# A change to a kernel

A Trainium2 kernel in raw Bass. Each change is traced through the code before it is run; then its result is given, and at the end why.

## The inputs

The reference program's inputs, by name, type and shape:

~~~text
x: float32 [8, 256, 128]
ctx_1024: float32 [8, 512, 128]
L0_attn_Wq: float32 [128, 128]
L0_attn_bq: float32 [128]
L0_attn_Wk: float32 [128, 128]
L0_attn_bk: float32 [128]
L0_attn_Wv: float32 [128, 128]
L0_attn_bv: float32 [128]
L0_attn_Wo: float32 [128, 128]
L0_attn_bo: float32 [128]
L0_xattn_Wq: float32 [128, 128]
L0_xattn_bq: float32 [128]
L0_xattn_Wk: float32 [128, 128]
L0_xattn_bk: float32 [128]
L0_xattn_Wv: float32 [128, 128]
L0_xattn_bv: float32 [128]
L0_xattn_Wo: float32 [128, 128]
L0_xattn_bo: float32 [128]
L0_ffn_router_w: float32 [8, 128]
L0_ffn_gate_w: float32 [8, 352, 128]
L0_ffn_up_w: float32 [8, 352, 128]
L0_ffn_down_w: float32 [8, 128, 352]
~~~

## The kernel

This version passes the check below. Parts that the changes do not touch are left out, as marked.

~~~python
from contextlib import ExitStack
import concourse.bass as bass
from concourse import mybir
F32 = mybir.dt.float32
F32R = mybir.dt.float32r
BF16 = mybir.dt.bfloat16
I32 = mybir.dt.int32
U32 = mybir.dt.uint32
ALU = mybir.AluOpType
ACT = mybir.ActivationFunctionType
AX = mybir.AxisListType
P = 128
LN_EPS = 1e-5
H, E = 16, 8
G, J = 4, 4
SCALE = 1.0 / float(E) ** 0.5
CEILING = 30.0
CH = 16
END = ("y2", "x2T", "lg", "ct")
PROJ = ("q2", "k2", "v2", "nq", "nk")
SELF = ("qk1", "v1", "s1", "p1T", "y1", "x1T")
SLOTS = {0: (("q2", "X"),), 1: (("k2", "Y"),), 2: (("qk1", "X"),), 3: (("v2", "Y"), ("worst", "Y")), 4: (("v1", "X"),),
         5: (("s1", "Y"),), 6: (("y2", "X"),), 7: (("p1T", "Y"),), 8: (("nq", "X"),), 9: (("y1", "Y"),), 10: (("x2T", "X"),),
         11: (("nk", "Y"),), 12: (("lg", "X"),), 13: (("x1T", "Y"),), 14: (("ct", "X"),)}
ORDER = tuple(s for n in range(CH) for s in SLOTS.get(n, ()))
BANK = dict(ORDER)
SLOT = {step: n for n, steps in SLOTS.items() for step, _ in steps}
ASIDE = {"aT": 5, "x2": 8, "x1": 11, "outputs": 15}
LOOP = (2, 6)
def parts(i, B):
    return ((END if 1 <= i <= B else ()) + (PROJ if 0 <= i + 1 < B else ()) + (SELF if 0 <= i + 2 < B else ())
            + (("worst",) if i == B else ()))
def fill_numbers(B):
    at, count = {}, {"X": 0, "Y": 0}
    for i in range(-2, B + 1):
        for step, bank in ORDER:
            if step in parts(i, B):
                count[bank] += 1
                at[step, i] = count[bank]
    return at
def wait_apart(eng, w, sem, count):
    if isinstance(count, int):
        eng.wait_ge(sem, count)
        return
    eng.compute_val(count)
    eng.wait_ge(w["sem"], w["n"])
    eng.wait_ge(sem, count)
def routing_buffers(sb):
    QT, NE = 2, 8
    r = {n: sb(n, [P, QT, NE]) for n in ("rank", "position", "mine")}
    r["chosen"] = sb("chosen", [P, QT, NE], BF16)
    r.update({n: sb(n, [P, QT]) for n in ("top", "first", "slot_f")})
    r["slot"] = sb("slot", [P, QT], U32)
    return r
def choose(V, link, r, route, logits):
    QT, NE = r["rank"].shape[1:]
    link(V.tensor_reduce(r["top"][:], logits, AX.X, ALU.max))
    for n in range(QT):
        last = V.scalar_tensor_tensor(r["rank"][:, n], logits[:, n], r["top"][:, n:n + 1], route["rank"], ALU.is_equal, ALU.mult)
    link(last)
    link(V.tensor_reduce(r["first"][:], r["rank"][:], AX.X, ALU.max))
    return V.tensor_tensor(r["chosen"][:], r["rank"][:], r["first"][:].unsqueeze(2).broadcast_to([P, QT, NE]), ALU.is_equal)
def count_chosen(mm, bank, r, w):
    NE = r["rank"].shape[2]
    first, second = r["chosen"][:, 0], r["chosen"][:, 1]
    earlier, ones = w["counting"][:, 0], w["counting"][:, 1]
    mm(bank[:, 0:NE], earlier, first)
    mm(bank[:, NE:2 * NE], earlier, second, True, False)
    mm(bank[:, NE:2 * NE], ones, first, False, True)
    mm(bank[:, 2 * NE:3 * NE], ones, first, True, False)
    return mm(bank[:, 2 * NE:3 * NE], ones, second, False, True)
def place_chosen(V, link, r, w, counts):
    QT, NE = r["rank"].shape[1:]
    link(V.tensor_tensor(r["position"][:], counts[:, 0:QT * NE].rearrange("p (t e) -> p t e", t=QT),
                         w["next_slot"][:].unsqueeze(1).broadcast_to([P, QT, NE]), ALU.add))
    link(V.tensor_tensor(w["next_slot"][:], w["next_slot"][:], counts[:, QT * NE:(QT + 1) * NE], ALU.add))
    link(V.tensor_tensor(r["mine"][:], r["position"][:], r["chosen"][:], ALU.mult))
    link(V.tensor_reduce(r["slot_f"][:], r["mine"][:], AX.X, ALU.add))
    return V.tensor_copy(r["slot"][:], r["slot_f"][:])
def list_buffers(sb, NE, NT):
    NS = NT + NE - 1
    r = {n: sb(n, [P, NE]) for n in ("tokens", "tiles", "ends", "before", "jump")}
    r.update({n: sb(n, [P, NS, NE]) for n in ("past", "jumps")})
    r.update({n: sb(n, [P, NS]) for n in ("expert_f", "jumped", "tile_f")})
    r["over"] = sb("over", [P, NE, NT])
    r["ahead"] = sb("ahead", [P, NE + 1])
    r["expert"] = sb("expert", [P, NS], I32)
    r["tile_at"] = sb("tile_at", [P, NS], I32)
    r["next_slot"] = sb("next_slot_int", [1, NE], I32)
    return r
def list_tiles(V, link, w):
    r, c = w["list"], w["route_consts"]
    NS, NE = r["past"].shape[1:]
    NT = r["over"].shape[2]
# ... lines 95 to 104 left out
    link(V.tensor_tensor(r["before"][:], r["tiles"][:], r["ends"][:], ALU.subtract))
# ... lines 106 to 111 left out
def fill_up(eng, w, experts_, filled_up):
    NE, NT = w["list"]["over"].shape[1:]
    for e in experts_:
        start = e * (NT + 1) * P
        row = eng.value_load(w["list"]["next_slot"][0:1, e:e + 1], min_val=start, max_val=start + NT * P)
        eng.dma_start(w["slots"][bass.ds(row, P)], w["empty"][:]).then_inc(filled_up, 16)
ROUTE_LINKS = 7
def attention(nc, ctx, w, io):
    B, S, D = io["x"].shape
    SC = io["ctxT"].shape[1] // B
    QT, KT = S // P, SC // P
    x_t = io["x"].rearrange("b (t p) d -> b p t d", p=P)
    at = fill_numbers(B)
    lo, hi = LOOP
    def number(step, i, back=0):
        if isinstance(i, int):
            return at[step, i - back]
        first = at[step, lo - back]
        each = at[step, lo + 1] - at[step, lo]
        return first + each * (i - lo)
# ... lines 132 to 135 left out
    def x1T_of(b):
        return w["x1T"][:, bass.ds(b, 1)].rearrange("p b s -> p (b s)")
    def sb(name, shape, dt=F32):
        return ctx.enter_context(nc.sbuf_tensor(name, shape, dt))
    def sem(name):
        return ctx.enter_context(nc.semaphore(name))
# ... lines 142 to 145 left out
    v1 = sb("v1", [P, QT, D])
# ... lines 147 to 165 left out
    kst = sb("kst", [P, 2, G, SC], F32R)
    qrep = sb("qrep", [P, G, S])
    qst = sb("qst", [P, 2, G, J, S], F32R)
    vaug = sb("vaug", [P, 2, KT, H, 32])
    NP2 = 4
    p2 = sb("p2", [P, NP2, J * S])
    oS = sb("oS", [P, G, S])
    oT = sb("oT", [P, 2, S])
    rden = sb("rden", [P, S])
    aT = sb("aT", [P, S])
    t2 = sb("t2", [P, QT, D])
    st2 = sb("st2", [P, QT, 6])
    mv2 = sb("mv2", [P, QT, 2])
    ve2 = sb("ve2", [P, QT])
    rstd2 = sb("rstd2", [P, QT])
    x2s = sb("x2s", [P, QT, D + 4])
    x2T = sb("x2T", [P, S])
    half = sb("half", [P, QT])
    warm = sb("warm_exp", [P, 1])
    r = routing_buffers(sb)
    qd = nc.dram_tensor("q_parts", [2, P, S], F32).ap()
    kd = nc.dram_tensor("k_parts", [2, P, SC], F32).ap()
    step_of_numbers = sb("step_of_numbers", [P, QT, 4], I32)
    od = nc.dram_tensor("outputs_and_sums", [2 * E, G, J, S], F32).ap()
    psS = ctx.enter_context(nc.psum_tensor("psS", [P, 2, J * S], F32))
    psO = ctx.enter_context(nc.psum_tensor("psO", [P, G, S], F32))
    psX = ctx.enter_context(nc.psum_tensor("psX", [P, 512], F32))
    psY = ctx.enter_context(nc.psum_tensor("psY", [P, 512], F32))
    ps = {"X": psX, "Y": psY}
    filled = {"X": sem("X_filled"), "Y": sem("Y_filled")}
    taken = {"X": sem("X_taken"), "Y": sem("Y_taken")}
    xT_in, xrow_in, ctx_in = sem("xT_in"), sem("xrow_in"), sem("ctx_in")
    xb_ready, rstd1_ready, x1b_ready, rstd2_ready = (
        sem(n) for n in ("xb_ready", "rstd1_ready", "x1b_ready", "rstd2_ready"))
    tokens_ready, routed, chosen_ready, slots_ready = (
        sem(n) for n in ("tokens_ready", "routed", "chosen_ready", "slots_ready"))
    next_ready, listed, filled_up = sem("next_slots_ready"), sem("listed"), sem("filled_up")
    half_set = sem("half_set")
    NE = w["next_slot"].shape[1]
    negmax_ready, shift_ready, rsum_ready = sem("negmax_ready"), sem("shift_ready"), sem("rsum_ready")
    t1_ready, st1_ready, mv1_ready, ve1_ready, x1_ready = (
        sem(n) for n in ("t1_ready", "st1_ready", "mv1_ready", "ve1_ready", "x1_ready"))
    t2_ready, st2_ready, mv2_ready, ve2_ready, x2_ready = (
        sem(n) for n in ("t2_ready", "st2_ready", "mv2_ready", "ve2_ready", "x2_ready"))
    qhigh_ready, khigh_ready, rden_ready = sem("qhigh_ready"), sem("khigh_ready"), sem("rden_ready")
    o_out, att_in, aT_ready = sem("outputs_out"), sem("outputs_in"), sem("aT_ready")
    bv_ready, wvo_done, wvo_ready = sem("bv_cols_ready"), sem("wvo_done"), sem("wvo_ready")
    norms_ready, worst_ready, worst_all_ready = sem("norm_products_ready"), sem("worst_ready"), sem("worst_of_all_ready")
    prod = sb("norm_products", [P, B])
    worst = sb("worst", [P, 1])
# ... lines 216 to 219 left out
    scores_done, probs_ready, pv_done, o_taken = (sem(n) for n in ("scores_done", "probs_ready", "pv_done", "o_taken"))
    block = ctx.enter_context(nc.Block())
    def rounds(eng, one):
        for i in range(-2, lo):
            one(i, i % 2, parts(i, B))
        with eng.Fori(0, (hi - lo) // 2) as r:
            for p in range(2):
                one(lo + p + 2 * r, p, parts(lo, B))
        for i in range(hi, B + 1):
            one(i, i % 2, parts(i, B))
    @block.sync
    def _(sp):
# ... lines 232 to 234 left out
        load_rows = lambda b: sp.dma_start(xrow[:], x_t[bass.ds(b, 1)].rearrange("b p t d -> p (b t) d")).then_inc(xrow_in, 16)
        load_ctx = lambda b: sp.dma_start(ctxb[:], io["ctxT"][:, bass.ds(b * SC, SC)]).then_inc(ctx_in, 16)
        load_x(0)
        load_rows(0)
        load_ctx(0)
        def one(i, p, steps):
            if "qk1" in steps and (not isinstance(i, int) or i > -2):
                sp.wait_ge(filled[BANK["v1"]], number("v1", i, 1))
                load_x(i + 2)
            if "y2" in steps:
                sp.wait_ge(o_taken, 2 * i)
                if not isinstance(i, int) or i > 1:
                    sp.wait_ge(att_in, 16 * (i - 1))
                for j in range(J):
                    sp.dma_start(od[:, :, j], oS[32 * j:32 * j + 2 * E]).then_inc(o_out, 16)
            if "qk1" in steps and (not isinstance(i, int) or i > -2):
                sp.wait_ge(xb_ready, i + 2)
                load_rows(i + 2)
            if isinstance(i, int) and i == 0:
# ... lines 254 to 256 left out
            if "k2" in steps:
                q = 1 - p
                for n in (number("k2", i), number("q2", i), 64 * (i + 1), 16 * (i + 2), CH * i, 64 * i, i - 1, number("v2", i)):
                    sp.compute_val(n)
                if not isinstance(i, int) or i >= 0:
                    sp.wait_ge(kst_in, 64 * (i + 1))
                    sp.wait_ge(qrep_in, 64 * (i + 1))
                sp.wait_ge(taken[BANK["q2"]], number("q2", i))
                sp.dma_start(qd.rearrange("c p s -> p c s"), qsplit[:].bitcast(F32)).then_inc(qd_in, 16)
                sp.wait_ge(taken[BANK["k2"]], number("k2", i))
                sp.dma_start(kd.rearrange("c p s -> p c s"), ksplit[:].bitcast(F32)).then_inc(kd_in, 16)
            if "y2" in steps:
                sp.wait_ge(o_out, 64 * i)
                if not isinstance(i, int) or i > 1:
                    sp.wait_ge(aT_ready, i - 1)
                sp.dma_start(oT[:], od.rearrange("(n e) g j s -> (e g j) n s", n=2)).then_inc(att_in, 16)
            if "k2" in steps:
                sp.wait_ge(qd_in, 16 * (i + 2))
                if not isinstance(i, int) or i >= 0:
                    sp.wait_ge(qst_ready, i + 1)
                for c in range(4):
# ... lines 278 to 285 left out
                if not isinstance(i, int) or i + 2 < B:
                    sp.wait_ge(filled[BANK["v2"]], number("v2", i))
                    load_ctx(i + 2)
        rounds(sp, one)
# ... lines 290 to 294 left out
    def _(pe):
        def mm(out_, l, r, start=True, stop=True, **k):
            return nc.tensor.matmul(out_, l, r, start=start, stop=stop, **k)
        def step(name, i, p):
            bank = ps[BANK[name]]
            fill = number(name, i)
            if not isinstance(fill, int) or fill > 1:
                pe.wait_ge(taken[BANK[name]], fill - 1)
            if name == "qk1":
                pe.wait_ge(xT_in, 16 * (i + 3))
# ... lines 305 to 308 left out
                    pe.wait_ge(w["sem"], w["n"])
# ... lines 310 to 315 left out
            elif name == "s1":
                pe.wait_ge(taken[BANK["qk1"]], number("qk1", i))
                for n in range(QT):
                    last = mm(bank[:, n * S:(n + 1) * S], qkT1[:, 0, n * P:(n + 1) * P], qkT1[:, 1, :])
# ... lines 320 to 324 left out
            elif name == "y1":
                pe.wait_ge(taken[BANK["v1"]], number("v1", i))
                for n in range(QT):
                    for kt in range(QT):
# ... lines 329 to 332 left out
                    last = nc.tensor.transpose(bank[:, n * P:(n + 1) * P], x1[:, n, :], w["ident"])
            elif name == "q2":
                pe.wait_ge(taken[BANK["x1T"]], number("x1T", i, 1))
                last = mm(bank[:, 0:S], w["wq2"][:], x1T_of(i + 1))
            elif name == "k2":
# ... lines 338 to 350 left out
            elif name == "y2":
                pe.wait_ge(aT_ready, i)
                for n in range(QT):
                    last = mm(bank[:, n * D:(n + 1) * D], aT[:, n * P:(n + 1) * P], w["wo2"][:])
            elif name == "x2T":
                pe.wait_ge(x2_ready, i)
                for n in range(QT):
                    last = nc.tensor.transpose(bank[:, n * P:(n + 1) * P], x2s[:, n, 0:D], w["ident"])
            elif name == "ct":
                pe.wait_ge(chosen_ready, i)
                last = count_chosen(mm, bank, r, w)
            elif name == "worst":
                pe.wait_ge(worst_ready, 1)
                last = nc.tensor.transpose(bank[0:1, 0:P], worst[:], w["ident"])
            else:
                pe.wait_ge(taken[BANK["x2T"]], number("x2T", i))
                for n in range(QT):
                    last = mm(bank[:, 8 * n:8 * n + 8], x2T[:, n * P:(n + 1) * P], w["router"][:])
            last.then_inc(filled[BANK[name]], 1)
        def scores(i, p, c):
            g, kt = c // KT, c % KT
            if c == 0:
                pe.wait_ge(kst_in, 64 * (i + 1))
                pe.wait_ge(qst_ready, i + 1)
            if c >= 2 or not isinstance(i, int) or i > 0:
                pe.wait_ge(probs_ready, CH * i + c - 1)
            for jj in range(J // 2):
                last = mm(psS[:, c % 2, jj * 2 * S:(jj + 1) * 2 * S], kst[:, p, g, kt * P:(kt + 1) * P],
                          qst[:, p, g, 2 * jj:2 * jj + 2, :])
            last.then_inc(scores_done, 1)
        def times_v(i, p, c):
            g, kt = c // KT, c % KT
            if c % 8 == 0 and (not isinstance(i, int) or i > 0):
                pe.wait_ge(o_taken, 2 * i - 1 + c // 8)
            pe.wait_ge(probs_ready, CH * i + c + 1)
            for j in range(J):
                last = mm(psO[32 * j:32 * j + 32, g, :], vaug[:, p, kt, G * g + j, :], p2[:, c % NP2, j * S:(j + 1) * S],
                          start=kt == 0, stop=kt == KT - 1, tile_position=(0, 32 * j), skip_group_check=True)
            last.then_inc(pv_done, 1)
# ... lines 390 to 407 left out
    def _(act):
        def one(i, p, steps):
            cross = not isinstance(i, int) or 0 <= i < B
            for c in range(CH):
# ... lines 412 to 417 left out
                if c == SLOT["qk1"] + 1 and "qk1" in steps:
                    bank = ps[BANK["qk1"]]
                    act.wait_ge(filled[BANK["qk1"]], number("qk1", i))
                    nc.scalar.activation(qkT1[:, 0, :], bank[:, 0:S], ACT.Identity, bias=w["bcol"][:, 0:1])
                    nc.scalar.activation(qkT1[:, 1, :], bank[:, S:2 * S], ACT.Identity,
                                         bias=w["bcol"][:, 1:2]).then_inc(taken[BANK["qk1"]], 1)
                    if isinstance(i, int) and i == -2:
                        act.wait_ge(wvo_done, 1)
                        nc.scalar.activation(wvo[:].rearrange("p n d -> p (n d)"), psO[:, 0, 0:2 * D], ACT.Identity).then_inc(wvo_ready, 1)
                if c == SLOT["s1"] + 1 and "s1" in steps:
                    act.wait_ge(shift_ready, i + 3)
                    for n in range(QT):
                        last = nc.scalar.activation(p1[:, n, :], ps[BANK["s1"]][:, n * S:(n + 1) * S], ACT.Exp, scale=SCALE,
                                                    bias=shift1[:, n:n + 1], accum_out=sum1[:, n:n + 1])
                    last.then_inc(taken[BANK["s1"]], 1)
        for dst, src in w["loads"]:
            act.dma_start(dst, src).then_inc(w["sem"], 16)
        act.wait_ge(half_set, 1)
        nc.scalar.activation(warm[:], half[:, 0:1], ACT.Exp)
        act.wait_ge(w["first_in"], 16 * len(w["first_loads"]))
# ... lines 438 to 442 left out
    def _(dve):
        V = nc.vector
        def read(name, i):
            dve.wait_ge(filled[BANK[name]], number(name, i))
            return ps[BANK[name]]
        def took(name, ins):
            ins.then_inc(taken[BANK[name]], 1)
        def split(name, i, dst, n, bias, high_ready):
            bank = read(name, i)
            V.tensor_scalar(dst[:, 0, :], bank[:, 0:n], bias, None, ALU.add).then_inc(high_ready, 1)
            dve.wait_ge(high_ready, i + 2)
            took(name, V.scalar_tensor_tensor(dst[:, 1, :], bank[:, 0:n], bias, dst[:, 0, :].bitcast(F32),
                                              ALU.add, ALU.subtract))
        def statistics(src, src_ready, st, st_ready, mv, mv_ready, ve, ve_ready, count):
            dve.wait_ge(src_ready, count)
            for n in range(QT):
                last = V.bn_stats(st[:, n, :], src[:, n, :])
            last.then_inc(st_ready, 1)
            wait_apart(dve, w, st_ready, count)
            for n in range(QT):
                last = V.bn_aggr(mv[:, n, :], st[:, n, :])
            last.then_inc(mv_ready, 1)
            dve.wait_ge(mv_ready, count)
            V.tensor_scalar(ve[:], mv[:, :, 1], LN_EPS, None, ALU.add).then_inc(ve_ready, 1)
        def outputs(half, count):
            dve.wait_ge(pv_done, count)
            V.tensor_copy(oS[:, 2 * half:2 * half + 2], psO[:, 2 * half:2 * half + 2]).then_inc(o_taken, 1)
        def step(name, i, p):
            if name == "k2":
# ... lines 472 to 497 left out
            elif name == "s1":
# ... lines 499 to 501 left out
                dve.wait_ge(negmax_ready, i + 3)
                V.tensor_scalar(shift1[:], negmax1[:], SCALE, None, ALU.mult).then_inc(shift_ready, 1)
            elif name == "nq":
                took(name, V.tensor_reduce(w["qnorm"][:, bass.ds(i + 1, 1)], read(name, i)[:, 0:S], AX.X, ALU.max))
            elif name == "nk":
                took(name, V.tensor_reduce(w["knorm"][:, bass.ds(i + 1, 1)], read(name, i)[:], AX.X, ALU.max))
            elif name == "p1T":
                bank = read(name, i)
                V.reciprocal(rsum1[:], sum1[:]).then_inc(rsum_ready, 1)
                took(name, V.tensor_copy(p1T[:].rearrange("p t d -> p (t d)"), bank[:]))
            elif name == "x2T":
# ... lines 513 to 515 left out
                dve.wait_ge(xb_ready, i + 3)
                dve.wait_ge(rsum_ready, i + 3)
                for n in range(QT):
                    last = V.scalar_tensor_tensor(t1[:, n, :], bank[:, n * D:(n + 1) * D], rsum1[:, n:n + 1], xb[:, n, :],
                                                  ALU.mult, ALU.add)
                last.then_inc(t1_ready, 1)
                dve.wait_ge(t1_ready, i + 3)
                dve.sem_inc(taken[BANK[name]], 1)
                statistics(t1, t1_ready, st1, st1_ready, mv1, mv1_ready, ve1, ve1_ready, i + 3)
            elif name == "worst":
                bank = read(name, i)
                V.tensor_reduce(worst_all[:], bank[0:1, 0:P], AX.X, ALU.max).then_inc(worst_all_ready, 1)
                dve.wait_ge(worst_all_ready, 1)
                dve.sem_inc(taken[BANK[name]], 1)
                V.tensor_scalar(w["unbounded"][:], worst_all[:], 0.98 * (CEILING / SCALE) ** 2, 0.0,
                                ALU.is_le, ALU.is_equal).then_inc(w["decided"], 1)
            elif name in ("lg", "ct"):
                links = [0 if name == "lg" else 3]
                def link(ins):
                    links[0] += 1
                    ins.then_inc(routed, 1)
                    dve.wait_ge(routed, ROUTE_LINKS * (i - 1) + links[0])
# ... lines 538 to 549 left out
        def x1b_of(b):
            return w["x1b"][:, bass.ds(b, 1)].rearrange("p b t d -> p (b t) d")
        def one(i, p, steps):
            cross = not isinstance(i, int) or 0 <= i < B
            if not isinstance(i, int) or i >= 1:
                outputs(1, CH * i)
            if isinstance(i, int) and i == B:
                V.tensor_tensor(prod[:], w["qnorm"][:], w["knorm"][:], ALU.mult).then_inc(norms_ready, 1)
                dve.wait_ge(norms_ready, 1)
                V.tensor_reduce(worst[:], prod[:], AX.X, ALU.max).then_inc(worst_ready, 1)
            for c in range(CH):
                if c == ASIDE["aT"] and "y2" in steps:
                    dve.wait_ge(att_in, 16 * i)
                    V.reciprocal(rden[:], oT[:, 1]).then_inc(rden_ready, 1)
                    dve.wait_ge(rden_ready, i)
                    V.tensor_tensor(aT[:], oT[:, 0], rden[:], ALU.mult).then_inc(aT_ready, 1)
                for name, _ in SLOTS.get(c, ()):
                    if name in steps and name != "qk1":
                        step(name, i, p)
                if c == ASIDE["x1"] and "x1T" in steps:
                    dve.wait_ge(rstd1_ready, i + 3)
# ... lines 571 to 586 left out
        dve.wait_ge(w["sem"], w["n"])
        dve.wait_ge(w["first_in"], 16 * len(w["first_loads"]))
        V.tensor_scalar(bv_cols[:], w["route_consts"]["ones"], w["bcol"][:, 4:5], None, ALU.mult).then_inc(bv_ready, 1)
        V.tensor_copy(w["heads"][:], w["same_head"]).then_inc(heads_ready, 1)
        V.tensor_copy(w["counting"][:, 0], w["route_consts"]["earlier"])
# ... lines 592 to 596 left out
        steps = [0]
        def link(ins):
            steps[0] += 1
            ins.then_inc(listed, 1)
            dve.wait_ge(listed, steps[0])
        list_tiles(V, link, w)
    @block.gpsimd
    def _(pool):
        Q = nc.gpsimd
        def one(i, p, steps):
            if "qk1" in steps:
                pool.wait_ge(xrow_in, 16 * (i + 3))
                if not isinstance(i, int) or i > -2:
                    pool.wait_ge(t1_ready, i + 2)
                Q.tensor_tensor(xb[:], xrow[:], w["bo1"][:].unsqueeze(1).broadcast_to([P, QT, D]), ALU.add).then_inc(xb_ready, 1)
            if "k2" in steps:
                if not isinstance(i, int) or i >= 0:
                    for name in ("nq", "nk"):
                        pool.wait_ge(filled[BANK[name]], number(name, i, 1))
                pool.wait_ge(khigh_ready, i + 2)
                Q.tensor_tensor(sk[:], ksplit[:, 0, :].bitcast(F32), ksplit[:, 0, :].bitcast(F32), ALU.mult).then_inc(sk_ready, 1)
                pool.wait_ge(qhigh_ready, i + 2)
                Q.tensor_tensor(sq[:], qsplit[:, 0, :].bitcast(F32), qsplit[:, 0, :].bitcast(F32), ALU.mult).then_inc(sq_ready, 1)
            if "y2" in steps:
                if not isinstance(i, int) or i > 1:
# ... lines 622 to 632 left out
            if "qk1" in steps:
                pool.wait_ge(ve1_ready, i + 3)
                Q.tensor_tensor(rstd1[:], ve1[:], half[:], ALU.pow).then_inc(rstd1_ready, 1)
                pool.wait_ge(x1_ready, i + 3)
                Q.tensor_tensor(x1b_of(i + 2), x1[:], w["bo2"][:].unsqueeze(1).broadcast_to([P, QT, D]), ALU.add).then_inc(x1b_ready, 1)
            if "y2" in steps:
                wait_apart(pool, w, slots_ready, i)
# ... lines 640 to 644 left out
        def x1b_of(b):
            return w["x1b"][:, bass.ds(b, 1)].rearrange("p b t d -> p (b t) d")
        Q.memset(half[:], -0.5).then_inc(half_set, 1)
        Q.memset(vaug[:, :, :, :, 2 * E:32], 0.0).then_inc(vaug_cleared, 1)
        Q.memset(vaug[:, :, :, :, E:2 * E], 1.0).then_inc(vaug_cleared, 1)
# ... lines 650 to 654 left out
        pool.wait_ge(w["sem"], w["n"])
        rounds(pool, one)
        pool.wait_ge(w["scattered"], 32 * B)
def exact_attention(nc, ctx, w, io):
    B, S, D = io["x"].shape
    SC = io["ctxT"].shape[1] // B
    QT, KT = S // P, SC // P
    CHUNKS, MAXIMA = G * KT, H * QT
    def sb(name, shape, dt=F32):
        return ctx.enter_context(nc.sbuf_tensor(name, shape, dt))
    def sem(name):
        return ctx.enter_context(nc.semaphore("e_" + name))
# ... lines 667 to 675 left out
    oS = sb("e_oS", [P, G, S])
    rden = sb("e_rden", [P, QT, H])
    att = sb("e_att", [P, QT, E, H])
    aT = sb("e_aT", [P, S])
# ... lines 680 to 690 left out
    qd = nc.dram_tensor("e_q_parts", [2, P, S], F32).ap()
    kd = nc.dram_tensor("e_k_parts", [2, P, SC], F32).ap()
    md = nc.dram_tensor("e_m_parts", [H, 2, S], F32).ap()
    psS = ctx.enter_context(nc.psum_tensor("e_psS", [P, 2, J * S], F32))
    psO = ctx.enter_context(nc.psum_tensor("e_psO", [P, G, S], F32))
    psX = ctx.enter_context(nc.psum_tensor("e_psX", [P, 512], F32))
    psY = ctx.enter_context(nc.psum_tensor("e_psY", [P, 512], F32))
# ... lines 698 to 700 left out
    took = {n: sem(n + "_taken") for n in names}
    ctx_in, kd_in, qd_in, md_in = sem("ctx_in"), sem("k_parts_out"), sem("q_parts_out"), sem("m_parts_out")
    kst_in, qst_in, mst_in = sem("kst_in"), sem("qst_in"), sem("m_rows_in")
    max_done, max_taken, scores_done, probs_ready, pv_done = (
        sem(n) for n in ("max_scores_done", "maximum_taken", "scores_done", "probs_ready", "pv_done"))
    o_taken, ve2_ready, rstd2_ready, x2_ready, step_done = (
        sem(n) for n in ("o_taken", "ve2_ready", "rstd2_ready", "x2_ready", "dve_step_done"))
    tokens_ready, chosen_ready, slots_ready = sem("tokens_ready"), sem("chosen_ready"), sem("slots_ready")
    next_ready, listed, filled_up = sem("next_slots_ready"), sem("listed"), sem("filled_up")
    half_set = sem("half_set")
    NE = w["next_slot"].shape[1]
    CLEARED = 7
    def for_batches(eng, one, prepare=lambda: None, finish=lambda: None):
        eng.wait_ge(w["decided"], 1)
        flag = eng.value_load(w["unbounded"][0:1, 0:1], min_val=0, max_val=1)
        with eng.If(flag > 0):
            prepare()
            with eng.Fori(0, B) as b:
                eng.wait_ge(start, b + CLEARED)
                one(b)
            eng.wait_ge(start, B + CLEARED)
            finish()
    block = ctx.enter_context(nc.Block())
    @block.sync
    def _(sp):
        def one(b):
            sp.dma_start(ctxb[:], io["ctxT"][:, bass.ds(b * SC, SC)]).then_inc(ctx_in, 16)
            sp.wait_ge(took["k2"], b + 1)
            sp.dma_start(kd.rearrange("c p s -> p c s"), ksplit[:].bitcast(F32)).then_inc(kd_in, 16)
            sp.wait_ge(took["q2"], b + 1)
            sp.dma_start(qd.rearrange("c p s -> p c s"), qsplit[:].bitcast(F32)).then_inc(qd_in, 16)
            sp.wait_ge(kd_in, 16 * (b + 1))
# ... lines 733 to 735 left out
            for c, part in enumerate((0, 0, 1)):
                for j in range(J):
                    r = 32 * c + E * j
                    sp.dma_start(qst[r:r + E, :, j, :].bitcast(F32),
                                 qd[part].rearrange("(g r) s -> r g s", g=G)[E * j:E * j + E]).then_inc(qst_in, 16)
            sp.wait_ge(took["mT"], b + 1)
            sp.dma_start(md, msplit[:].bitcast(F32)).then_inc(md_in, 16)
            sp.wait_ge(md_in, 16 * (b + 1))
# ... lines 744 to 747 left out
        def finish():
            sp.wait_ge(next_ready, 1)
            fill_up(sp, w, range(NE), filled_up)
            sp.wait_ge(filled_up, 16 * NE)
        for_batches(sp, one, finish=finish)
    @block.tensor
    def _(pe):
        def mm(out_, l, r, start_=True, stop=True, **k):
            return nc.tensor.matmul(out_, l, r, start=start_, stop=stop, **k)
        def one(b):
            x1T_b = w["x1T"][:, bass.ds(b, 1)].rearrange("p b s -> p (b s)")
            pe.wait_ge(ctx_in, 16 * (b + 1))
            mm(psY[:], w["wk2"][:], ctxb[:]).then_inc(done["k2"], 1)
            mm(psX[:, 0:S], w["wq2"][:], x1T_b).then_inc(done["q2"], 1)
            pe.wait_ge(took["q2"], b + 1)
            for t in range(KT):
                last = mm(psX[:, t * D:(t + 1) * D], ctxb[:, t * P:(t + 1) * P], w["wv2"][:])
            last.then_inc(done["v2"], 1)
            pe.wait_ge(took["k2"], b + 1)
            pe.wait_ge(took["v2"], b + 1)
            pe.wait_ge(kst_in, 48 * (b + 1))
            pe.wait_ge(qst_in, 192 * (b + 1))
# ... lines 770 to 776 left out
                last = nc.tensor.transpose(psY[0:H, t * P:(t + 1) * P], m2[:, t].rearrange("p j g -> p (j g)"), w["ident"])
            last.then_inc(done["mT"], 1)
            pe.wait_ge(mst_in, 64 * (b + 1))
            for c in range(CHUNKS):
# ... lines 781 to 790 left out
                last.then_inc(pv_done, 1)
            pe.wait_ge(o_taken, b + 1)
            for n, (name, bank) in enumerate((("T0", psX), ("T1", psY))):
                for g in range(G):
                    last = nc.tensor.transpose(bank[:, g * P:(g + 1) * P], oS[:, g, n * P:(n + 1) * P], w["ident"])
                last.then_inc(done[name], 1)
            pe.wait_ge(took["T1"], b + 1)
            for n in range(QT):
                last = nc.tensor.transpose(psX[:, n * P:(n + 1) * P], att[:, n].rearrange("p e h -> p (e h)"), w["ident"])
            last.then_inc(done["aT"], 1)
            pe.wait_ge(took["aT"], b + 1)
            for n in range(QT):
                last = mm(psY[:, n * D:(n + 1) * D], aT[:, n * P:(n + 1) * P], w["wo2"][:])
            last.then_inc(done["y2"], 1)
            pe.wait_ge(x2_ready, b + 1)
            for n in range(QT):
                last = nc.tensor.transpose(psX[:, n * P:(n + 1) * P], x2s[:, n, 0:D], w["ident"])
            last.then_inc(done["x2T"], 1)
            pe.wait_ge(took["x2T"], b + 1)
            for n in range(QT):
                last = mm(psY[:, 8 * n:8 * n + 8], x2T[:, n * P:(n + 1) * P], w["router"][:])
# ... lines 812 to 816 left out
    def _(act):
        def one(b):
            for c in range(CHUNKS):
                if c >= 2:
                    act.wait_ge(pv_done, CHUNKS * b + c - 1)
                act.wait_ge(scores_done, CHUNKS * b + c + 1)
                nc.scalar.activation(p2[:, c % 2, :], psS[:, c % 2, :], ACT.Exp, scale=SCALE).then_inc(probs_ready, 1)
        for_batches(act, one)
    @block.vector
    def _(dve):
        V = nc.vector
        def prepare():
            V.memset(kst[96:128].rearrange("p g s -> p (g s)").bitcast(F32), 1.0).then_inc(start, 1)
            V.memset(qst[:].rearrange("p g j s -> p (g j s)").bitcast(F32), 0.0).then_inc(start, 1)
            V.tensor_copy(w["next_slot"][:], w["route_consts"]["region"]).then_inc(start, 1)
        LINKS = 8 + ROUTE_LINKS
        def one(b):
            links = [0]
            def link(ins):
                links[0] += 1
                ins.then_inc(step_done, 1)
                wait_apart(dve, w, step_done, LINKS * b + links[0])
            def read(name, bank):
                dve.wait_ge(done[name], b + 1)
                return bank
            def split(name, dst, bank, n, bias):
                read(name, bank)
                link(V.tensor_scalar(dst[:, 0, :], bank[:, 0:n], bias, None, ALU.add))
                V.scalar_tensor_tensor(dst[:, 1, :], bank[:, 0:n], bias, dst[:, 0, :].bitcast(F32),
                                       ALU.add, ALU.subtract).then_inc(took[name], 1)
            split("k2", ksplit, psY, SC, w["bcol"][:, 3:4])
            split("q2", qsplit, psX, S, w["bcol"][:, 2:3])
            V.tensor_tensor(vaug[:, :, :, 0:E], read("v2", psX)[:].rearrange("p (t h e) -> p t h e", t=KT, h=H),
                            w["bv2"][:].rearrange("p (h e) -> p h e", h=H).unsqueeze(1).broadcast_to([P, KT, H, E]),
                            ALU.add).then_inc(took["v2"], 1)
            for n in range(MAXIMA):
                g, j, t = n // (J * QT), n // QT % J, n % QT
# ... lines 854 to 857 left out
            V.scalar_tensor_tensor(msplit[:, 1, :], psY[0:H, 0:S], -1.0, msplit[:, 0, :].bitcast(F32),
                                   ALU.mult, ALU.subtract).then_inc(took["mT"], 1)
            dve.wait_ge(pv_done, CHUNKS * (b + 1))
            V.tensor_copy(oS[:], psO[:]).then_inc(o_taken, 1)
            for n, (name, bank) in enumerate((("T0", psX), ("T1", psY))):
                T = read(name, bank)[:].rearrange("p (h c) -> p h c", c=32)
                link(V.reciprocal(rden[:, n, :], T[:, :, E]))
                V.tensor_tensor(att[:, n].rearrange("p e h -> p h e"), T[:, :, 0:E], rden[:, n, :].unsqueeze(2).broadcast_to([P, H, E]),
                                ALU.mult).then_inc(took[name], 1)
            V.tensor_copy(aT[:], read("aT", psX)[:, 0:S]).then_inc(took["aT"], 1)
            link(V.tensor_tensor(t2[:], read("y2", psY)[:, 0:QT * D].rearrange("p (t d) -> p t d", t=QT),
                                 w["x1b"][:, bass.ds(b, 1)].rearrange("p b t d -> p (b t) d"), ALU.add))
# ... lines 870 to 879 left out
            last.then_inc(x2_ready, 1)
            V.tensor_copy(x2T[:], read("x2T", psX)[:, 0:S]).then_inc(took["x2T"], 1)
            choose(V, link, r, w["route_consts"],
                   read("lg", psY)[:, 0:8 * QT].rearrange("p (t e) -> p t e", t=QT)).then_inc(chosen_ready, 1)
# ... lines 884 to 887 left out
        def finish():
            V.tensor_copy(w["list"]["next_slot"][:], w["next_slot"][0:1]).then_inc(next_ready, 1)
            steps = [0]
            def link(ins):
                steps[0] += 1
                ins.then_inc(listed, 1)
                dve.wait_ge(listed, steps[0])
            list_tiles(V, link, w)
        for_batches(dve, one, prepare, finish)
    @block.gpsimd
    def _(pool):
        Q = nc.gpsimd
        def prepare():
            Q.memset(vaug[:, :, :, E:32], 0.0).then_inc(vaug_cleared, 1)
            pool.wait_ge(vaug_cleared, 1)
            Q.memset(vaug[:, :, :, E:E + 1], 1.0).then_inc(start, 1)
            Q.memset(half[:], -0.5).then_inc(start, 1)
            Q.iota(numbers, [[P, QT], [0, 4]], base=-S, channel_multiplier=1).then_inc(start, 1)
            Q.iota(step_of_numbers[:], [[0, QT], [0, 4]], base=S, channel_multiplier=0).then_inc(start, 1)
        def one(b):
            Q.tensor_tensor(numbers, numbers, step_of_numbers[:], ALU.add).then_inc(tokens_ready, 1)
            pool.wait_ge(ve2_ready, b + 1)
            Q.tensor_tensor(rstd2[:], ve2[:], half[:], ALU.pow).then_inc(rstd2_ready, 1)
            wait_apart(pool, w, slots_ready, b + 1)
            pool.wait_ge(tokens_ready, b + 1)
            for n in range(QT):
                Q.indirect_dma_start(out=w["slots"], out_offset=bass.IndirectOffsetOnAxis(ap=r["slot"][:, n:n + 1], axis=0),
                                     in_=x2s[:, n, :], in_offset=None).then_inc(w["scattered"], 16)
        for_batches(pool, one, prepare)
def experts(nc, ctx, w, io):
    out = io["out"].rearrange("b s d -> (b s) d")
    NTOK, D = out.shape
    NT, NE, F = NTOK // P, w["gu"].shape[1], w["gu"].shape[2] // 2
    NS = NT + NE - 1
    FC = w["down"].shape[2]
    tail = F - (FC - 1) * P
    def sb(name, shape, dt=F32):
        return ctx.enter_context(nc.sbuf_tensor(name, shape, dt))
    def sem(name):
        return ctx.enter_context(nc.semaphore(name))
    expert, tile_at = w["list"]["expert"], w["list"]["tile_at"]
    LEAD = 6
# ... lines 930 to 944 left out
    psX = ctx.enter_context(nc.psum_tensor("psXs", [P, 512], F32))
    psG = ctx.enter_context(nc.psum_tensor("psG", [P, 2, 512], F32))
    psU = ctx.enter_context(nc.psum_tensor("psU", [P, 2, 512], F32))
    psH = ctx.enter_context(nc.psum_tensor("psH", [P, 512], F32))
    psY = ctx.enter_context(nc.psum_tensor("psYs", [P, 2, 512], F32))
# ... lines 950 to 956 left out
        sem(n) for n in ("st3_ready", "mv3_ready", "ve3_ready", "rstd3_ready", "y3_ready"))
    hid_cleared, half_set = sem("hid_cleared"), sem("half_set")
# ... lines 959 to 961 left out
    def pipeline(eng, one):
        BODY = 4
        loops = (NS - 1 - LEAD) // BODY
        for s in range(LEAD):
            one(s, s % 2, s // 2)
        with eng.Fori(0, loops) as r:
            for k in range(BODY):
                one(LEAD + k + BODY * r, k % 2, (LEAD + k) // 2 + BODY // 2 * r)
        for s in range(LEAD + BODY * loops, NS + 3):
            one(s, s % 2, s // 2)
    def inside(s, back):
        return not isinstance(s, int) or 0 <= s - back < NS
    def of(tiles, s):
        return tiles[:, bass.ds(s, 1)].rearrange("p s c -> p (s c)")
    @block.vector
    def _(dve):
        V = nc.vector
# ... lines 979 to 1004 left out
        def mm(out_, l, r, start=True, stop=True):
            return nc.tensor.matmul(out_, l, r, start=start, stop=stop)
        pe.wait_ge(w["background_in"], 16 * len(w["background"]))
        def turn(p, h):
            pe.wait_ge(x_turn_in[p], 16 * (h + 1))
            nc.tensor.transpose(psX[:, 0:P], x_turn[:, p, :], w["ident"]).then_inc(xT_done, 1)
# ... lines 1011 to 1039 left out
                    last = nc.tensor.transpose(psH[:, n * P:(n + 1) * P], hid[:, 1 - p, n * P:(n + 1) * P], w["ident"])
# ... lines 1041 to 1048 left out
        def turned(s, p):
            act.wait_ge(xT_done, s + 1)
            if inside(s, 2):
                act.wait_ge(gu_done, s - 1)
            nc.scalar.activation(xsT[:, p, :], psX[:, 0:P], ACT.Identity).then_inc(xT_taken, 1)
# ... lines 1054 to 1070 left out
    def _(sp):
        sp.wait_ge(w["background_in"], 16 * len(w["background"]))
        def one(s, p, h):
            if inside(s, 0):
                place = sp.value_load(tile_at[0:1, bass.ds(s, 1)], min_val=0, max_val=NE * (NT + 1))
                if inside(s, 2):
                    sp.wait_ge(xT_done, s - 1)
                sp.dma_start(x_turn[:, p], of(tile_rows, place)[:, 0:D]).then_inc(x_turn_in[p], 16)
                if inside(s, 2):
                    sp.wait_ge(xs_in[p], 16 * h)
                sp.dma_start(of(xs, s), of(tile_rows, place)).then_inc(xs_in[p], 16)
        pipeline(sp, one)
    @block.gpsimd
    def _(pool):
        nc.gpsimd.memset(half3[:], -0.5).then_inc(half_set, 1)
        pool.wait_ge(half_set, 1)
        def one(s, p, h):
# ... lines 1088 to 1090 left out
            if inside(s, 3):
                Q = nc.gpsimd
# ... lines 1093 to 1103 left out
def decoder_layer(nc, x, xT, ctxT, first_weights, weights, bias_rows, gate_up, down, out):
    B, S, D = x.shape
    NT = B * S // P
    NE, F = down.shape[0], down.shape[1]
    NS = NT + NE - 1
    io = {"x": x, "xT": xT, "ctxT": ctxT, "out": out}
    with ExitStack() as whole:
        def sb(name, shape, dt=F32):
            return whole.enter_context(nc.sbuf_tensor(name, shape, dt))
        w = {"heads": sb("heads", [P, P], F32R)}
        route = {}
        def columns(tile, parts_):
            at = 0
            for into, name, n in parts_:
                into[name] = tile[:, at:at + n]
                at += n
            assert at == tile.shape[1]
# ... lines 1121 to 1135 left out
        w["scattered"] = whole.enter_context(nc.semaphore("rows_scattered"))
# ... lines 1137 to 1139 left out
        w["slots"] = nc.dram_tensor("slots", [(NE * (NT + 1) + 1) * P, D + 4], F32).ap()
# ... lines 1141 to 1145 left out
        w["decided"] = whole.enter_context(nc.semaphore("decided"))
        w["first_in"] = whole.enter_context(nc.semaphore("first_weights_in"))
# ... lines 1148 to 1152 left out
        w["sem"] = whole.enter_context(nc.semaphore("weights_in"))
        w["background_in"] = whole.enter_context(nc.semaphore("background_in"))
        w["empty_ready"] = whole.enter_context(nc.semaphore("empty_ready"))
# ... lines 1156 to 1161 left out
def _laid_out(x, ctx_1024, **inputs):
    import numpy as np
    plain = np.ascontiguousarray
    B, S, D = x.shape
    NE, F, _ = inputs["L0_ffn_gate_w"].shape
    NT = B * S // P
    out = {"x": plain(x), "xT": plain(x.reshape(B * S, D).T), "ctxT": plain(ctx_1024.reshape(-1, D).T)}
    W = lambda layer, n: inputs[f"L0_{layer}_W{n}"]
# ... lines 1170 to 1179 left out
    out["weights"] = np.concatenate(
# ... lines 1181 to 1183 left out
        + f32(p[:, None] // E == p[None, :] // E,
# ... lines 1185 to 1187 left out
              np.tile(np.arange(NE) * (NT + 1) * P, (P, 1)),
              np.tile(np.arange(NE) * (NT + 1), (P, 1)),
              np.tile(np.arange(NE, 0, -1), (P, 1)),
              np.ones((P, NE)),
              np.tile(np.arange(NT) * P, (P, 1)),
              np.tile(np.arange(NT + NE - 1), (P, 1))), axis=1)
    out["bias_rows"] = np.concatenate([b("attn", "o"), b("xattn", "v"), b("xattn", "o")])
    return out
def kernel(**inputs):
    import numpy as np
    import concourse.bacc as bacc
    from concourse.bass_utils import run_bass_kernel_spmd
    nc = bacc.Bacc("TRN2", target_bir_lowering=False, num_devices=1)
    arrays = _laid_out(**{k: np.asarray(v) for k, v in inputs.items()})
    args = {n: nc.dram_tensor(n, a.shape, mybir.dt.from_np(a.dtype), kind="ExternalInput").ap() for n, a in arrays.items()}
    shape = inputs["x"].shape
    out = nc.dram_tensor("out", shape, F32, kind="ExternalOutput").ap()
    decoder_layer(nc, out=out, **args)
    r = run_bass_kernel_spmd(nc, [arrays], core_ids=[0])
    return r.results[0]["out"]
~~~

## The check

Each version is built for the chip and then run in the instruction-level simulator with its race detector on. The run must end, and the outputs must be finite and agree with the reference within bounds. A version can fail by a data race, a semaphore race, a deadlock, NaN or inf, wrong values, a read of memory that it has not written, or a refusal by the build. The simulator fills memory that was never written with NaN and refuses most reads of bytes that still belong to an earlier tile.

## Change 1, to the kernel above

~~~diff
--- before.py
+++ after.py
@@ -19,7 +19,8 @@
 END = ("y2", "x2T", "lg", "ct")
 PROJ = ("q2", "k2", "v2", "nq", "nk")
 SELF = ("qk1", "v1", "s1", "p1T", "y1", "x1T")
-SLOTS = {0: (("q2", "X"),), 1: (("k2", "Y"),), 2: (("qk1", "X"),), 3: (("v2", "Y"), ("worst", "Y")), 4: (("v1", "X"),),
+LAST = ("T0", "T1", "aT", "worst")
+SLOTS = {0: (("q2", "X"),), 1: (("k2", "Y"),), 2: (("qk1", "X"),), 3: (("v2", "Y"), ("T0", "X"), ("T1", "Y")), 4: (("v1", "X"), ("aT", "X"), ("worst", "Y")),
          5: (("s1", "Y"),), 6: (("y2", "X"),), 7: (("p1T", "Y"),), 8: (("nq", "X"),), 9: (("y1", "Y"),), 10: (("x2T", "X"),),
          11: (("nk", "Y"),), 12: (("lg", "X"),), 13: (("x1T", "Y"),), 14: (("ct", "X"),)}
 ORDER = tuple(s for n in range(CH) for s in SLOTS.get(n, ()))
@@ -29,7 +30,7 @@
 LOOP = (2, 6)
 def parts(i, B):
     return ((END if 1 <= i <= B else ()) + (PROJ if 0 <= i + 1 < B else ()) + (SELF if 0 <= i + 2 < B else ())
-            + (("worst",) if i == B else ()))
+            + (LAST if i == B else ()))
 def fill_numbers(B):
     at, count = {}, {"X": 0, "Y": 0}
     for i in range(-2, B + 1):
@@ -172,6 +173,8 @@
     oS = sb("oS", [P, G, S])
     oT = sb("oT", [P, 2, S])
     rden = sb("rden", [P, S])
+    rden_rows = sb("rden_rows", [P, QT, H])
+    att_rows = sb("att_rows", [P, QT, E, H])
     aT = sb("aT", [P, S])
     t2 = sb("t2", [P, QT, D])
     st2 = sb("st2", [P, QT, 6])
@@ -200,7 +203,7 @@
     tokens_ready, routed, chosen_ready, slots_ready = (
         sem(n) for n in ("tokens_ready", "routed", "chosen_ready", "slots_ready"))
     next_ready, listed, filled_up = sem("next_slots_ready"), sem("listed"), sem("filled_up")
-    half_set = sem("half_set")
+    half_set, rden_rows_ready = sem("half_set"), sem("rden_rows_ready")
     NE = w["next_slot"].shape[1]
     negmax_ready, shift_ready, rsum_ready = sem("negmax_ready"), sem("shift_ready"), sem("rsum_ready")
     t1_ready, st1_ready, mv1_ready, ve1_ready, x1_ready = (
@@ -241,7 +244,7 @@
             if "qk1" in steps and (not isinstance(i, int) or i > -2):
                 sp.wait_ge(filled[BANK["v1"]], number("v1", i, 1))
                 load_x(i + 2)
-            if "y2" in steps:
+            if "y2" in steps and "T0" not in steps:
                 sp.wait_ge(o_taken, 2 * i)
                 if not isinstance(i, int) or i > 1:
                     sp.wait_ge(att_in, 16 * (i - 1))
@@ -265,7 +268,7 @@
                 sp.dma_start(qd.rearrange("c p s -> p c s"), qsplit[:].bitcast(F32)).then_inc(qd_in, 16)
                 sp.wait_ge(taken[BANK["k2"]], number("k2", i))
                 sp.dma_start(kd.rearrange("c p s -> p c s"), ksplit[:].bitcast(F32)).then_inc(kd_in, 16)
-            if "y2" in steps:
+            if "y2" in steps and "T0" not in steps:
                 sp.wait_ge(o_out, 64 * i)
                 if not isinstance(i, int) or i > 1:
                     sp.wait_ge(aT_ready, i - 1)
@@ -359,6 +362,15 @@
             elif name == "ct":
                 pe.wait_ge(chosen_ready, i)
                 last = count_chosen(mm, bank, r, w)
+            elif name in ("T0", "T1"):
+                n = int(name == "T1")
+                pe.wait_ge(o_taken, 2 * i)
+                for g in range(G):
+                    last = nc.tensor.transpose(bank[:, g * P:(g + 1) * P], oS[:, g, n * P:(n + 1) * P], w["ident"])
+            elif name == "aT":
+                pe.wait_ge(taken[BANK["T1"]], number("T1", i))
+                for n in range(QT):
+                    last = nc.tensor.transpose(bank[:, n * P:(n + 1) * P], att_rows[:, n].rearrange("p e h -> p (e h)"), w["ident"])
             elif name == "worst":
                 pe.wait_ge(worst_ready, 1)
                 last = nc.tensor.transpose(bank[0:1, 0:P], worst[:], w["ident"])
@@ -522,6 +534,17 @@
                 dve.wait_ge(t1_ready, i + 3)
                 dve.sem_inc(taken[BANK[name]], 1)
                 statistics(t1, t1_ready, st1, st1_ready, mv1, mv1_ready, ve1, ve1_ready, i + 3)
+            elif name in ("T0", "T1"):
+                n = int(name == "T1")
+                T = read(name, i)[:].rearrange("p (h c) -> p h c", c=32)
+                V.reciprocal(rden_rows[:, n, :], T[:, :, E]).then_inc(rden_rows_ready, 1)
+                dve.wait_ge(rden_rows_ready, n + 1)
+                took(name, V.tensor_tensor(att_rows[:, n].rearrange("p e h -> p h e"), T[:, :, 0:E],
+                                           rden_rows[:, n, :].unsqueeze(2).broadcast_to([P, H, E]), ALU.mult))
+            elif name == "aT":
+                V.tensor_copy(aT[:], read(name, i)[:, 0:S]).then_inc(aT_ready, 1)
+                dve.wait_ge(aT_ready, i)
+                dve.sem_inc(taken[BANK[name]], 1)
             elif name == "worst":
                 bank = read(name, i)
                 V.tensor_reduce(worst_all[:], bank[0:1, 0:P], AX.X, ALU.max).then_inc(worst_all_ready, 1)
@@ -558,7 +581,7 @@
                 dve.wait_ge(norms_ready, 1)
                 V.tensor_reduce(worst[:], prod[:], AX.X, ALU.max).then_inc(worst_ready, 1)
             for c in range(CH):
-                if c == ASIDE["aT"] and "y2" in steps:
+                if c == ASIDE["aT"] and "y2" in steps and "T0" not in steps:
                     dve.wait_ge(att_in, 16 * i)
                     V.reciprocal(rden[:], oT[:, 1]).then_inc(rden_ready, 1)
                     dve.wait_ge(rden_ready, i)
@@ -707,7 +730,6 @@
         sem(n) for n in ("o_taken", "ve2_ready", "rstd2_ready", "x2_ready", "dve_step_done"))
     tokens_ready, chosen_ready, slots_ready = sem("tokens_ready"), sem("chosen_ready"), sem("slots_ready")
     next_ready, listed, filled_up = sem("next_slots_ready"), sem("listed"), sem("filled_up")
-    half_set = sem("half_set")
     NE = w["next_slot"].shape[1]
     CLEARED = 7
     def for_batches(eng, one, prepare=lambda: None, finish=lambda: None):
~~~

### Trace

1. The hunks in order.
- `SLOTS`: T0 (X) and T1 (Y) enter slot 3, aT (X) enters slot 4, `worst` moves from slot 3 to slot 4 on Y.
- `parts`: `LAST` = T0, T1, aT, worst when `i == B`.
- SBUF: new `rden_rows` [128,2,16] and `att_rows` [128,2,8,16], 128 + 1024 bytes per partition. New semaphore `rden_rows_ready`.
- SP: both y2 blocks (oS to `od`, `od` to `oT`) skipped when T0 is in the round.
- PE: eight transposes of `oS` into psX and psY, then two of `att_rows` into psX.
- DVE: reciprocal and multiply for T0 and T1, copy to `aT` for aT, and the `ASIDE["aT"]` block skipped in round B.
- `exact_attention`: `half_set` removed.

2. Numbering. In round B the order is T0(X), T1(Y), aT(X), worst(Y), y2, x2T, lg, ct (all X). `fill_numbers` walks `ORDER`, so with the last X fill of round B-1 called x, T0 = x+1, aT = x+2, y2 = x+3, x2T = x+4, lg = x+5, ct = x+6. With y the last Y fill, T1 = y+1 and worst = y+2. Rounds -2 to B-1 contain none of these names, so every earlier number is unchanged. Could the loop formula `first + each * (i - lo)` shift? It uses rounds 2 and 3 of the old steps and their neighbours before B, which do not change.

3. PE, T0. The common wait is `taken[X] >= x`, so the `ct` reader of round B-1 is finished. Then `pe.wait_ge(o_taken, 2 * i)` gives 2B. DVE opens round B with `outputs(1, CH * i)`, whose increment is that of the second half for batch B-1; two increments per batch over B batches make 2B. Both halves of `oS` are therefore written before the first read.

4. Can that wait hold up `times_v` that `outputs(1, CH*B)` needs? `pv_done` must reach 16B, and PE is in-order. The PE round loop is in the lines left out, so its lag is not printed. Scores use two psS slots and `p2` has four, with probs for chunk c-2 required before scores c. A lag of up to three chunks puts the last `times_v` at slots 0 to 2 of round B, ahead of slot 3. This stays a residual risk, without a printed line showing a fault.

5. Are the bytes of `oS` all defined? `times_v` writes 32 rows per j, at 32*j, from `vaug[..., 32]`: columns 0 to 7 values, 8 to 15 ones by memset, 16 to 31 zeros by memset. Four j cover 128 partitions, and `V.tensor_copy` copies all of them. The transposes read no unwritten byte.

6. Layout. `bank[:, g*P:(g+1)*P]` receives columns g*128 + 32*j + c, so `(h c)` with c=32 gives h = 4g+j, the head named by `G * g + j`. `T[:, :, E]` is column 8, the sum. `att_rows[:, n]` flattened over `e h` has index e*16+h. The replaced route uses `(e g j)`, also e*16 + 4g + j, as rows of `aT`. The transposed output `bank[:, n*P:(n+1)*P]` places queries n*128 onward, matching `aT[:, n*P:...]` in y2. Shapes and order agree.

7. DVE, T0 then T1. `read` waits filled X at x+1. Reciprocal raises `rden_rows_ready` to 1 and the wait asks `n + 1` = 1; for T1, 2 and 2. Each increment is awaited before the next, so no other increment can meet the wait. The Trainium skill's Vector engine page says a same-engine read-after-write needs a semaphore; this wait supplies it. The multiply has one PSUM input and one SBUF input, which the PSUM page permits, and its completion raises taken to x+1 or y+1.

8. PE, aT. Common wait: `taken[X] >= x+1`, so T0's multiply has finished reading psX and writing `att_rows[:, 0]`. The extra wait `taken[Y] >= y+1` covers `att_rows[:, 1]`. Overwriting psX is safe. While DVE reads psX for T0, PE may fill psY for T1; those are separate 2 KiB banks.

9. DVE, aT. `V.tensor_copy(aT[:], ...)` raises `aT_ready`. Earlier rounds 1 to B-1 raised it to B-1; the skipped ASIDE block leaves exactly B in round B. The wait on B completes, then `sem_inc` takes X to x+2. PE's y2 waits `taken[X] >= x+2` and `aT_ready >= B`; both hold. Could this copy overwrite `aT` while y2 of round B-1 reads it? DVE processes y2 of B-1 earlier and waits its `filled`, raised by PE's last matmul of that step; matmuls complete in order.

10. `worst` in slot 4. PE waits `taken[Y] >= y+1` and `worst_ready >= 1`, the latter raised by DVE before its slot loop. DVE reads it after aT. PE issues T0, T1, aT, worst and DVE consumes the same order. PE aT needs DVE T0 and T1; DVE aT needs PE aT; worst needs T1. No arrow turns back.

11. Waits lost with the SP blocks. Round B no longer raises `o_out` to 64B nor `att_in` to 16B. Printed users of the B values were only the skipped lines: SP's own `o_out` wait and DVE's `att_in` wait. Some of DVE's, PE's and the pool's lines are left out. Is the SP read of `oS` in round B-1 finished before `outputs(1, 16B)` writes? DVE in round B-1 waits `att_in >= 16*(B-1)`, and SP issued that DMA only after `o_out >= 64*(B-1)`. That also leaves no SP transfer pending on `oS`, `od` or `oT` at the end.

12. Later users of psX and psY: y2, x2T, lg and ct follow by the same taken chain, x+3 to x+6. The pool's `nq` and `nk` waits use earlier numbers.

13. Removed `half_set` in `exact_attention`: the printed memset there raises `start`, and the seven increments (three on DVE, four on Pool) still match `CLEARED = 7`. No printed line uses the removed name. The semaphore count is plus one, minus one. The SBUF total cannot be formed; growth is 1152 bytes.

14. Dispatch: `T0`, `T1` and `aT` get branches ahead of the PE `else`, and on DVE ahead of `worst`. `BANK` and `SLOT` contain them through `SLOTS`; `ASIDE["aT"]` is a different dictionary. ACT looks only at its own names in the printed part.

15. Weighing. Riskiest new access: PE reading `oS` in round B, closed by `pe.wait_ge(o_taken, 2 * i)` against the `outputs` increments; next, PE reading `att_rows`, closed by the two taken waits. What stays open is the unprinted lag of `times_v` and the space total. No fault is found, so the forecast is that the version passes.

Verdict before the run: it passes the check (chance of passing: 88 in 100).

### Result

The version passed the check.

## Why change 1 passed

A near version deadlocked:

~~~text
DeadlockException: Deadlock detected!
simulate(): machine quiescent with 5 timeline(s) still parked — deadlock:
  The program has branches, so an instruction said to be still to come may never run.
  Core 0: SP is stuck at I-326 (EventSemaphore, just before kernel.py:275): outputs_out (Sem142) is 448 and must be >= 512. Everything found on this core that adds to it has run; SP I-321 (DMACopy, kernel.py:252) is the last in program order.
[cut]
~~~

From that version to this one:

~~~diff
--- before.py
+++ after.py
@@ -269,5 +269,5 @@
                 sp.wait_ge(taken[BANK["k2"]], number("k2", i))
                 sp.dma_start(kd.rearrange("c p s -> p c s"), ksplit[:].bitcast(F32)).then_inc(kd_in, 16)
-            if "y2" in steps:
+            if "y2" in steps and "T0" not in steps:
                 sp.wait_ge(o_out, 64 * i)
                 if not isinstance(i, int) or i > 1:
~~~

The easiest place to break is SP's y2 work in the last round. It has two halves: one issues four DMAs on `o_out`, 16 each, and the other begins with `sp.wait_ge(o_out, 64 * i)`. Both now carry `if "y2" in steps and "T0" not in steps:`, so the increments and the wait that needs them leave together.

The near version kept plain `if "y2" in steps:` on the second half. Its message gives `outputs_out (Sem142) is 448 and must be >= 512`. That is 64 × 7 present against 64 × 8 demanded, so B is 8 and round 8 issued no output DMA. The message adds that everything found on this core that adds to it has run. A wait whose increments were skipped and not replaced to the same count can never be met; that rule follows from the code and the message.

The other side also matches. DVE's `dve.wait_ge(att_in, 16 * i)` is skipped by the same condition. `aT_ready` still reaches B, because the new aT branch raises it. The new transposes of `oS` stand behind `pe.wait_ge(o_taken, 2 * i)`, and those of `att_rows` behind `taken` of T0 (X) and of T1 (Y). The simulator pass does not settle behaviour on the chip.

The trace in hindsight. The forecast was right. Step 11 decided it for SP: round B drops the raise of `o_out` to 64B, and its printed waiter is skipped too. It did not spell out the hang that a half-applied condition gives. Steps 3, 8 and 9 close the new reads and the `aT_ready` count. 

Step 4's lag of `times_v` was a guess about left-out lines. Step 9's claim that DVE waits on y2's `filled` also rests on left-out lines, though `read` for T0 waits for a later X fill, which orders the copy after y2 of round B-1. The pass settles that lag and the SBUF total for this build and simulated run.

To carry over. When one round of a pipeline takes another path, check for each semaphore that the skipped increments and every wait counting on them, on every engine, are skipped under the same condition or replaced to the same count.
